# Clearing of the expert table spread over the early attention iterations, with the iteration loop split for the engines that clear and scatter

A Trainium2 kernel in raw Bass, reviewed for correctness before it was run.

## The reference

~~~python
import numpy as np
import jax
import jax.numpy as jnp
def _softmax(x, axis=-1):
    return jax.nn.softmax(x, axis=axis)
def _gelu(x):
    return jax.nn.gelu(x, approximate=True)
def _silu(x):
    return jax.nn.silu(x)
def _sigmoid(x):
    return jax.nn.sigmoid(x)
def _layernorm(x, axis=-1, eps=1e-05):
    m = jnp.mean(x, axis=axis, keepdims=True)
    v = jnp.var(x, axis=axis, keepdims=True)
    return (x - m) / jnp.sqrt(v + eps)
def _scatter_add(tgt, idx, src, axis=0):
    return tgt.at[idx].add(src)
def _segment_sum(src, seg, n):
    return jax.ops.segment_sum(src, seg, n)
kernel_name = 'mk_seq_postln_d1_jaxref_r4_a902ff'
def setup_inputs(seed: int=0):
    np.random.seed(seed)
    _w = jnp.asarray
    def _L0_attn_setup():
        import jax, jax.numpy as jnp
        import numpy as np
        DIM = 256
        N_HEADS = 16
        HEAD_DIM = DIM // N_HEADS
        SCALE = HEAD_DIM ** (-0.5)
        key = jax.random.key(seed)
        k1, k2, k3 = jax.random.split(key, 3)
        x = jax.random.normal(k1, (4, 512, DIM), dtype=jnp.float32)
        w_qkv = jax.random.normal(k2, (DIM, 3 * DIM), dtype=jnp.float32) * DIM ** (-0.5)
        w_proj = jax.random.normal(k3, (DIM, DIM), dtype=jnp.float32) * DIM ** (-0.5)
        b_proj = jnp.zeros((DIM,), dtype=jnp.float32)
        return {'x': x, 'w_qkv': w_qkv, 'w_proj': w_proj, 'b_proj': b_proj}
    _L0_attn_in = _L0_attn_setup()
    def _L0_ffn_setup():
        import jax, jax.numpy as jnp
        import numpy as np
        B, C, D = (2, 512, 256)
        I = 512
        E, K = (8, 2)
        CF = 1.25
        key = jax.random.key(seed)
        k1, k2, k3, k4 = jax.random.split(key, 4)
        scale = 0.02
        return {'hidden_states': jax.random.normal(k1, (B, C, D), jnp.float32), 'Wg': jax.random.normal(k2, (E, D), jnp.float32) * scale, 'W1': jax.random.normal(k3, (E, D, 2 * I), jnp.float32) * scale, 'W2': jax.random.normal(k4, (E, I, D), jnp.float32) * scale}
    _L0_ffn_in = _L0_ffn_setup()
    _d = {'L0_attn_x': _L0_attn_in['x'], 'L0_attn_w_qkv': _L0_attn_in['w_qkv'], 'L0_attn_w_proj': _L0_attn_in['w_proj'], 'L0_attn_b_proj': _L0_attn_in['b_proj'], 'L0_ffn_Wg': _L0_ffn_in['Wg'], 'L0_ffn_W1': _L0_ffn_in['W1'], 'L0_ffn_W2': _L0_ffn_in['W2']}
    _x0 = _d['L0_attn_x']
    _d['L0_attn_x'] = jax.random.normal(jax.random.fold_in(jax.random.key(seed), 1), (32, 512, 256), dtype=_x0.dtype)
    del _x0
    return _d
def reference(L0_attn_x, L0_attn_w_qkv, L0_attn_w_proj, L0_attn_b_proj, L0_ffn_Wg, L0_ffn_W1, L0_ffn_W2):
    def _L0_attn_ref(x, w_qkv, w_proj, b_proj):
        import jax, jax.numpy as jnp
        import numpy as np
        DIM = 256
        N_HEADS = 16
        HEAD_DIM = DIM // N_HEADS
        SCALE = HEAD_DIM ** (-0.5)
        b, s, d = x.shape
        qkv = (x @ w_qkv).reshape(b, s, 3, N_HEADS, HEAD_DIM)
        q, k, v = jnp.moveaxis(qkv, 2, 0)
        scores = jnp.einsum('bqhd,bkhd->bhqk', q, k) * SCALE
        attn = jax.nn.softmax(scores, axis=-1)
        out = jnp.einsum('bhqk,bkhd->bqhd', attn, v).reshape(b, s, d)
        return out @ w_proj + b_proj
    def _L0_ffn_ref(hidden_states, Wg, W1, W2):
        import jax, jax.numpy as jnp
        import numpy as np
        B, C, D = (2, 512, 256)
        I = 512
        E, K = (8, 2)
        CF = 1.25
        Bx, Cx, d = hidden_states.shape
        N = Bx * Cx
        cap = int(N * K * CF / E)
        x = hidden_states.reshape(N, d)
        logits = x @ Wg.T
        top_v, top_i = jax.lax.top_k(logits, K)
        gates = jax.nn.softmax(top_v, axis=-1)
        flat_e = top_i.reshape(N * K)
        gates_f = gates.reshape(N * K)
        tok = jnp.repeat(jnp.arange(N), K)
        onehot = jax.nn.one_hot(flat_e, E, dtype=jnp.int32)
        pos = jnp.cumsum(onehot, axis=0) - 1
        pos_f = jnp.take_along_axis(pos, flat_e[:, None], axis=1)[:, 0]
        keep = pos_f < cap
        pos_safe = jnp.where(keep, pos_f, cap)
        exp_batches = jnp.zeros((E, cap, d), x.dtype).at[flat_e, pos_safe].set(x[tok], mode='drop')
        h = jnp.einsum('ecd,edf->ecf', exp_batches, W1)
        inp, gate = jnp.split(h, 2, axis=-1)
        h = jax.nn.gelu(inp, approximate=False) * gate
        exp_out = jnp.einsum('eci,eid->ecd', h, W2)
        gathered = exp_out[flat_e, jnp.minimum(pos_safe, cap - 1)]
        contrib = jnp.where(keep, gates_f, 0.0)[:, None] * gathered
        out = jax.ops.segment_sum(contrib, tok, num_segments=N)
        return out.reshape(Bx, Cx, d)
    x = L0_attn_x
    x = _layernorm(x + _L0_attn_ref(x, L0_attn_w_qkv, L0_attn_w_proj, L0_attn_b_proj), axis=-1)
    x = _layernorm(x + _L0_ffn_ref(x, L0_ffn_Wg, L0_ffn_W1, L0_ffn_W2), axis=-1)
    return x
_drawn_inputs = setup_inputs
def setup_inputs(seed=0):
    import zlib
    import numpy as np
    out = dict(_drawn_inputs(seed))
    spreads = {'L0_attn_b_proj': (0.0, 0.1)}
    factors = {'L0_ffn_Wg': 3.652, 'L0_ffn_W1': 3.188, 'L0_ffn_W2': 3.181}
    for name, (base, spread) in spreads.items():
        noise = np.random.default_rng([zlib.crc32(name.encode()), seed]).standard_normal(out[name].shape)
        drawn = base * np.exp(spread * noise) if base else spread * noise
        out[name] = jnp.asarray(drawn.astype(out[name].dtype))
    for name, factor in factors.items():
        out[name] = (out[name] * factor).astype(out[name].dtype)
    return out
~~~

## The kernel before

This version passed the check below.

Parts that the change does not touch are left out, as marked.

~~~python
from contextlib import ExitStack
import concourse.bass as bass
from concourse import mybir
P = 128
TILES = 4
SEQ = P * TILES
DIM = 256
KT = DIM // P
HEADS = 16
HD = DIM // HEADS
GROUPS = 4
HG = HEADS // GROUPS
GP = HG * HD
STACK = 4 * HD
AUG = 2
UNITS = HG * TILES
ALL = GROUPS * UNITS
RING = 8
ROWS = 3
EXPERTS = 8
TOPK = 2
FF = 512
FT = FF // P
SCALE = HD ** -0.5
EPS = 1e-5
ROW = DIM + 4
C_ID, C_DIFF, C_G1, C_E0 = DIM, DIM + 1, DIM + 2, DIM + 3
FAR = 1 << 20
F32 = mybir.dt.float32
F32R = mybir.dt.float32r
BF16 = mybir.dt.bfloat16
U32 = mybir.dt.uint32
ALU = mybir.AluOpType
ACT = mybir.ActivationFunctionType
AX = mybir.AxisListType
ROUNDS = [
    (0, 1, "x1T0", -2), (0, 3, "x1T1", -2), (0, 5, "peak3", -1), (0, 7, "turn1", -1), (0, 9, "xT0", 1),
    (0, 11, "logit", -2), (0, 13, "xT1", 1), (0, 15, "logitT", -2),
    (1, 3, "qk0", 1), (1, 5, "peak0", 0), (1, 7, "turn2", -1), (1, 11, "qk1", 1), (1, 15, "qk2", 1),
    (2, 1, "place", -2), (2, 3, "qk3", 1), (2, 5, "peak1", 0), (2, 7, "turn3", -1), (2, 11, "oT0", -1), (2, 13, "oT1", -1),
    (2, 15, "proj0", -1),
    (3, 3, "proj1", -1), (3, 5, "peak2", 0), (3, 7, "turn0", 0), (3, 11, "v0", 1), (3, 15, "v1", 1),
]
NAMES = [r[2] for r in ROUNDS]
OFFSET = {r[2]: r[3] for r in ROUNDS}
AT = {(r[0], r[1]): r[2] for r in ROUNDS}
def wait(engine, sem, value):
    if not isinstance(value, int) or value > 0:
        engine.wait_ge(sem, value)
def settle(engine, sem):
    engine.sem_inc(sem, 1)
def wait_emptied(engine, s_free, bank_and_value):
    bank, value = bank_and_value
    wait(engine, s_free[bank], value)
class Iteration:
    def __init__(self, pair, odd, n_seq):
        self.pair = pair
        self.b = 2 * pair + odd
        self.odd = odd % 2
        self.known = isinstance(pair, int)
        self.n_seq = n_seq
    def on(self, offset):
        return not self.known or 0 <= self.b + offset < self.n_seq
    def rounds_before(self, b, name):
        total = 0
        for c in range(-1, b + 1):
            for n in NAMES:
                if c == b and n == name:
                    return total
                total += 0 <= c + OFFSET[n] < self.n_seq
        return total
    def number(self, name, shift=0):
        if self.known:
            return self.rounds_before(self.b + shift, name), 0
        return (len(NAMES) * (self.odd + shift - 2) + self.rounds_before(2, NAMES[0]) + NAMES.index(name),
                2 * len(NAMES))
    def full(self, name, shift=0):
        known, per_pair = self.number(name, shift)
        return self.pair * per_pair + (known + 1) if per_pair else known + 1
    def bank(self, name):
        return self.number(name)[0] % 2
    def emptied(self, name, shift=0, rounds=0):
        known, per_pair = self.number(name, shift)
        known -= rounds
        value = known // 2 + 1
        return known % 2, (self.pair * (per_pair // 2) + value if per_pair else value)
def iterations(engine, n_seq, body):
    for b in (-1, 0, 1):
        body(Iteration(b // 2, b % 2, n_seq))
    with engine.Fori(1, n_seq // 2 - 1) as pair:
        body(Iteration(pair, 0, n_seq))
        body(Iteration(pair, 1, n_seq))
    for b in range(n_seq - 2, n_seq + 2):
        body(Iteration(b // 2, b % 2, n_seq))
def attention(nc, x, w_qkv, w_proj, b_proj, w_gate, x1_dram, table):
    n_seq = x.shape[0]
    cap = table.shape[0] // EXPERTS
    n_fill = table.shape[0] // SEQ
    x_rows = x.rearrange("b (p t) c -> b p (t c)", t=TILES)
    x1_rows = x1_dram.rearrange("(b p t) c -> b p t c", p=P, t=TILES)
    table_rows = table.rearrange("(n p t) c -> n p (t c)", p=P, t=TILES)
    with ExitStack() as ctx:
        def sb(name, shape, dt=F32):
            return ctx.enter_context(nc.sbuf_tensor(name, shape, dt))
        def psum(name, shape):
            return ctx.enter_context(nc.psum_tensor(name, shape, F32))
        def sem(name):
            return ctx.enter_context(nc.semaphore(name))
        ps_rows = [psum(f"ps_rows{i}", [P, SEQ]) for i in range(ROWS)]
        ps_cols = [psum(f"ps_cols{i}", [P, SEQ]) for i in range(2)]
        ps_pv = psum("ps_pv", [P, SEQ])
        ps_round = [psum(f"ps_round{i}", [P, SEQ]) for i in range(2)]
        ident = sb("ident", [P, P])
        before = sb("before", [P, P], BF16)
        ones = sb("ones", [P, P], BF16)
        half = sb("half", [P, TILES])
        number = sb("number", [P, EXPERTS])
        w_in = sb("w_in", [P, KT, 3 * DIM])
        w_qk_hi = sb("w_qk_hi", [P, KT, 4, P], F32R)
        w_qk_lo = sb("w_qk_lo", [P, KT, 4, P], F32R)
        w_v_hi = sb("w_v_hi", [P, KT, DIM], F32R)
        w_v_lo = sb("w_v_lo", [P, KT, DIM], F32R)
        w_out = sb("w_out", [P, KT, DIM])
        bias = sb("bias", [P, DIM])
        gate_rows = sb("gate_rows", [EXPERTS, DIM])
        gate_t = sb("gate_t", [P, KT, EXPERTS])
        zero_rows = sb("zero_rows", [2 * UNITS, P])
        blank = sb("blank", [P, TILES, ROW])
        xs = sb("xs", [P, TILES, DIM])
        xb = [sb(f"xb{i}", [P, TILES, DIM]) for i in range(2)]
        x_t_hi = sb("x_t_hi", [P, KT, SEQ], F32R)
        x_t_lo = sb("x_t_lo", [P, KT, SEQ], F32R)
        qk_hi = [sb(f"qk_hi{i}", [P, 4, SEQ], F32R) for i in range(2)]
        qk_lo = [sb(f"qk_lo{i}", [P, 4, SEQ], F32R) for i in range(2)]
        v = [sb(f"v{i}", [P, TILES, HEADS, HD + 1]) for i in range(2)]
        q_stack = [sb(f"q_stack{g}", [P, HG, SEQ], F32R) for g in range(GROUPS)]
        k_stack = [sb(f"k_stack{g}", [P, HG, SEQ], F32R) for g in range(GROUPS)]
        peak = [sb(f"peak{i}", [P, UNITS]) for i in range(2)]
        peak_parts = [sb(f"peak_parts{i}", [P, 2 * UNITS], F32R) for i in range(2)]
        peak_rows = [sb(f"peak_rows{i}", [2 * UNITS, P]) for i in range(2)]
        probs = sb("probs", [P, RING, SEQ])
        pv = sb("pv", [P, SEQ])
        rsum = sb("rsum", [P, UNITS])
        o = sb("o", [P, TILES, DIM])
        o_t = sb("o_t", [P, KT, SEQ])
        y = sb("y", [P, TILES, DIM])
        stats = sb("stats", [P, TILES, 6])
# ... lines 148 to 150 left out
        row = [sb(f"row{i}", [P, TILES, ROW]) for i in range(2)]
        x1_t = sb("x1_t", [P, KT, SEQ])
        logit_t = sb("logit_t", [EXPERTS, SEQ])
        logit = sb("logit", [P, TILES, EXPERTS])
        top = sb("top", [P, TILES, 8])
# ... lines 156 to 177 left out
        s_wqk = sem("s_wqk")
        s_blank = sem("s_blank")
        s_gate = sem("s_gate")
        s_fill = sem("s_fill")
        s_x = sem("s_x")
        s_xb = sem("s_xb")
# ... lines 184 to 186 left out
        s_max = sem("s_max")
        s_phi = sem("s_phi")
        s_parts = sem("s_parts")
        s_cols = sem("s_cols")
        s_exp = sem("s_exp")
        s_pv = sem("s_pv")
        s_pvout = sem("s_pvout")
        s_full = sem("s_full")
        s_free = [sem(f"s_free{i}") for i in range(2)]
        s_xhi = sem("s_xhi")
        s_hi = sem("s_hi")
        s_rsum = sem("s_rsum")
        s_bn = sem("s_bn")
        s_pool = sem("s_pool")
        s_x1 = sem("s_x1")
        s_y = sem("s_y")
        s_route = sem("s_route")
        s_lead = sem("s_lead")
        s_slot = sem("s_slot")
        s_scatter = sem("s_scatter")
        s_waited_sp, s_waited_pool = sem("s_waited_sp"), sem("s_waited_pool")
        s_waited_pe, s_waited_dve = sem("s_waited_pe"), sem("s_waited_dve")
        ROUTE = 28
        COUNTED, LED = 15, 16
        block = ctx.enter_context(nc.Block())
        @block.sync
        def _(sp):
            sp.dma_start(xs[:].rearrange("p t c -> p (t c)"), x_rows[0]).then_inc(s_x, 16)
            sp.dma_start(w_in[:], w_qkv.rearrange("(k p) n -> p k n", p=P)).then_inc(s_weights, 16)
            sp.dma_start(w_out[:], w_proj.rearrange("(k p) n -> p k n", p=P)).then_inc(s_weights, 16)
            sp.dma_start(gate_rows[:], w_gate).then_inc(s_weights, 16)
            sp.dma_start(bias[:], b_proj.rearrange("(a n) -> a n", a=1).to_broadcast([P, DIM])).then_inc(s_weights, 16)
            sp.wait_ge(s_zero, 1)
            filled = [0]
            def fill(n):
                for i in range(filled[0], min(filled[0] + n, n_fill)):
                    if i == 0:
                        sp.wait_ge(s_blank, 2)
                    sp.dma_start(table_rows[i], blank[:].rearrange("p t c -> p (t c)")).then_inc(s_fill, 16)
                filled[0] = min(filled[0] + n, n_fill)
            fill(n_fill // 10)
            def body(it):
                b = it.b
                for s in range(4):
                    g, off = (s + 1) % 4, 0 if s < 3 else 1
                    if it.on(off):
                        wait(sp, s_cols, (b + (off - 1)) * 64 + (UNITS * (g + 1)))
                        settle(sp, s_waited_sp)
                        wait_emptied(sp, s_free, it.emptied("qk3", off - 1))
                        if it.known and b + off == 0:
                            sp.wait_ge(s_pad, 3 * g + 3)
                        par = (it.odd + off) % 2
                        m, part = g // 2, slice(GP * (g % 2), GP * (g % 2) + GP)
                        hi, lo = qk_hi[par], qk_lo[par]
                        for r, (a, c) in enumerate([(hi, hi), (lo, hi), (hi, lo), (lo, lo)]):
                            rows = slice(HD * r, HD * r + HD)
                            sp.dma_start(q_stack[g][rows].bitcast(F32), a[part, m, :].bitcast(F32)).then_inc(s_stack[g], 16)
                            sp.dma_start(k_stack[g][rows].bitcast(F32), c[part, 2 + m, :].bitcast(F32)).then_inc(s_stack[g], 16)
                        sp.dma_start(q_stack[g][STACK:STACK + AUG].bitcast(F32), zero_rows[:]).then_inc(s_stack[g], 16)
                    g, off = (s - 1) % 4, 0 if s > 0 else -1
                    if it.on(off):
                        wait_emptied(sp, s_free, it.emptied(f"peak{g}"))
                        sp.dma_start(q_stack[g][STACK:STACK + AUG].bitcast(F32), peak_rows[g % 2][:]).then_inc(s_aug[g], 16)
                    if s == 0 and it.on(-2):
                        wait(sp, s_x1, (b - 1) * TILES)
                        settle(sp, s_waited_sp)
                        sp.dma_start(x1_rows[b - 2], row[it.odd][:, :, 0:DIM]).then_inc(s_y, 16)
                    if s == 3 and it.on(2):
                        sp.wait_ge(s_xb, b + 2)
                        settle(sp, s_waited_sp)
                        sp.wait_ge(s_full, it.full("xT1"))
                        settle(sp, s_waited_sp)
                        sp.dma_start(xs[:].rearrange("p t c -> p (t c)"), x_rows[b + 2]).then_inc(s_x, 16)
                    if it.known and (b, s) >= (-1, 3):
                        fill(n_fill * 9 // 80)
            iterations(sp, n_seq, body)
            sp.wait_ge(s_fill, 16 * n_fill)
            sp.wait_ge(s_y, 16 * n_seq)
        @block.gpsimd
        def _(pool):
            pool.memset(ident[:], 0.0).then_inc(s_const, 1)
            pool.memset(before[:], 1.0).then_inc(s_const, 1)
            pool.memset(ones[:], 1.0).then_inc(s_const, 1)
            pool.memset(half[:], -0.5).then_inc(s_const, 1)
            pool.memset(blank[:], 0.0).then_inc(s_blank, 1)
            pool.iota(number[:], [[1, EXPERTS]], base=0, channel_multiplier=0,
                      allow_small_or_imprecise_dtypes=True).then_inc(s_const, 1)
            pool.iota(token[:], [[1, TILES]], base=0, channel_multiplier=TILES,
                      allow_small_or_imprecise_dtypes=True).then_inc(s_const, 1)
            pool.wait_ge(s_const, 6)
            pool.affine_select(out=ident[:], in_=ident[:], compare_op=ALU.not_equal, fill=1.0, base=0,
                               pattern=[[-1, P]], channel_multiplier=1).then_inc(s_const, 1)
            pool.affine_select(out=before[:], in_=before[:], compare_op=ALU.is_gt, fill=0.0, base=0,
                               pattern=[[1, P]], channel_multiplier=-1).then_inc(s_const, 1)
            pool.wait_ge(s_blank, 1)
            pool.memset(blank[:].bitcast(U32)[:, :, C_ID:C_ID + 1], FAR).then_inc(s_blank, 1)
            for g in range(GROUPS):
                if g == 0:
                    pool.wait_ge(s_blank, 2)
                else:
                    pool.wait_ge(s_pad, 3 * g)
                pool.memset(k_stack[g][STACK:].bitcast(F32), 0.0).then_inc(s_pad, 1)
                pool.wait_ge(s_pad, 3 * g + 1)
                pool.memset(k_stack[g][STACK:STACK + AUG].bitcast(F32), 1.0).then_inc(s_pad, 1)
                pool.wait_ge(s_pad, 3 * g + 2)
                pool.memset(q_stack[g][STACK:].bitcast(F32), 0.0).then_inc(s_pad, 1)
            pool.wait_ge(s_pad, 3 * GROUPS)
            pool.wait_ge(s_weights, 64)
            def body(it):
                b = it.b
                for s in range(4):
                    if s == 3:
                        if it.on(-1):
                            pool.wait_ge(s_bn, 8 * b)
                            settle(pool, s_waited_pool)
                            pool.tensor_scalar(var_eps[:], mv[:, :, 1], EPS, None, ALU.add).then_inc(s_pool, 1)
                            pool.wait_ge(s_pool, 2 * b - 1)
                            pool.tensor_tensor(rstd[:], var_eps[:], half[:], ALU.pow).then_inc(s_pool, 1)
                            pool.wait_ge(s_pool, 2 * b)
                            wait(pool, s_scatter, (b - 2) * (16 * TOPK * TILES))
                            wait(pool, s_y, (b - 2) * 16)
                            settle(pool, s_waited_pool)
                            for t in range(TILES):
                                pool.tensor_scalar(row[1 - it.odd][:, t, 0:DIM], y[:, t, :], mv[:, t, 0:1], rstd[:, t:t + 1],
                                                   ALU.subtract, ALU.mult).then_inc(s_x1, 1)
                        if it.on(1):
                            pool.wait_ge(s_x, 16 * (b + 2))
                            if it.on(-1):
                                wait_emptied(pool, s_free, it.emptied("proj1"))
                            pool.tensor_tensor(xb[(it.odd + 1) % 2][:], xs[:],
                                               bias[:].rearrange("p (a c) -> p a c", a=1).to_broadcast([P, TILES, DIM]),
                                               ALU.add).then_inc(s_xb, 1)
                        if it.on(-2):
                            pool.wait_ge(s_slot, b - 1)
                            pool.wait_ge(s_fill, 16 * n_fill)
                            settle(pool, s_waited_pool)
                            for k in range(TOPK):
                                for t in range(TILES):
                                    c = k * TILES + t
                                    pool.indirect_dma_start(
                                        table, bass.IndirectOffsetOnAxis(ap=slot[:, c:c + 1], axis=0), row[it.odd][:, t, :], None,
                                        bounds_check=table.shape[0] - 1, oob_is_err=False).then_inc(s_scatter, 16)
            iterations(pool, n_seq, body)
            pool.wait_ge(s_scatter, 16 * TOPK * TILES * n_seq)
        @block.tensor
        def _(pe):
            pe.wait_ge(s_weights, 64)
            pe.wait_ge(s_const, 8)
            for k in range(KT):
                last = pe.transpose(ps_round[0][:, k * EXPERTS:(k + 1) * EXPERTS], gate_rows[:, k * P:(k + 1) * P],
                                    ident[0:EXPERTS, 0:EXPERTS])
            last.then_inc(s_gate, 1)
            pe.wait_ge(s_gate, 2)
            pe.wait_ge(s_wqk, 2)
            pe.wait_ge(s_zero, 2)
            def round_(it, name):
                b = it.b
                ps_m = ps_round[it.bank(name)]
                wait_emptied(pe, s_free, it.emptied(name, rounds=2))
                kind, n = name.rstrip("0123"), int(name[-1]) if name[-1].isdigit() else 0
                def result_of(earlier, shift=0):
                    if it.emptied(earlier, shift)[0] != it.bank(name):
                        wait_emptied(pe, s_free, it.emptied(earlier, shift))
                if kind == "peak":
                    pe.wait_ge(s_parts, (b + OFFSET[name]) * GROUPS + (n + 1))
                    last = pe.transpose(ps_m[0:2 * UNITS, 0:P], peak_parts[n % 2][:].bitcast(F32), ident[:])
                elif kind == "xT":
                    pe.wait_ge(s_x, 16 * (b + 2))
                    for t in range(TILES):
                        last = pe.transpose(ps_m[:, t * P:(t + 1) * P], xs[:, t, n * P:(n + 1) * P], ident[:])
                elif kind == "qk":
                    if n == 0:
                        result_of("xT1")
                    for k in range(KT):
                        for p, (w, tok) in enumerate([(w_qk_hi, x_t_hi), (w_qk_hi, x_t_lo), (w_qk_lo, x_t_hi)]):
                            last = pe.matmul(ps_m[:], w[:, k, n, :], tok[:, k, :], start=k + p == 0,
# ... lines 363 to 397 left out
                elif kind == "logitT":
                    result_of("logit")
                    settle(pe, s_waited_pe)
                    for t in range(TILES):
                        last = pe.transpose(ps_m[:, t * EXPERTS:(t + 1) * EXPERTS], logit_t[:, t * P:(t + 1) * P],
                                            ident[0:EXPERTS, 0:EXPERTS])
                else:
                    pe.wait_ge(s_route, (b - 2) * ROUTE + COUNTED)
                    pe.matmul(ps_m[:, 0:EXPERTS], before[:], row_count[:], start=True, stop=False)
                    last = pe.matmul(ps_m[:, 0:EXPERTS], ones[:], carry[:], start=False, stop=True)
                last.then_inc(s_full, 1)
            def body(it):
                b = it.b
                for s in range(4):
                    for j in range(UNITS):
                        if it.on(0):
                            if j == 0:
                                pe.wait_ge(s_stack[s], (b + 1) * (16 * 9))
                            n = s * UNITS + j
                            last_use = n - ROWS if n >= ROWS else (ALL - 1 - (ALL - 1 - n) % ROWS) - ALL
                            wait(pe, s_max, b * ALL + (last_use + 1))
                            t, h = j % TILES, j // TILES
                            pe.matmul(ps_rows[n % ROWS][:], q_stack[s][:, h, t * P:(t + 1) * P],
                                      k_stack[s][:, h, :], start=True, stop=True).then_inc(s_rows, 1)
                        g, off = (s + 2) % 4, -1 if s < 2 else 0
                        if it.on(off):
                            if j == 0:
# ... lines 425 to 429 left out
                        if j % HG == 1:
                            t = j // HG - 1
                            g, off = ((s + 2) % 4, -1 if s < 2 else 0) if t >= 0 else ((s + 1) % 4, -1 if s < 3 else 0)
                            t %= TILES
                            if it.on(off):
# ... lines 435 to 442 left out
                        name = AT.get((s, j))
                        if name and it.on(OFFSET[name]):
                            round_(it, name)
            iterations(pe, n_seq, body)
        @block.scalar
        def _(act):
            def body(it):
# ... lines 450 to 455 left out
                def empty(s, j):
                    name = AT.get((s, j))
                    if name and it.on(OFFSET[name]):
                        ps_m = ps_round[it.bank(name)]
                        kind, n = name.rstrip("0123"), int(name[-1]) if name[-1].isdigit() else 0
                        if kind == "peak":
                            beta = b + OFFSET[name]
                            if n >= 2:
                                act.wait_ge(s_aug[n - 2], (beta + 1) * 16)
                            else:
                                wait(act, s_aug[n + 2], beta * 16)
                            copy_out(name, peak_rows[n % 2][:], ps_m[0:2 * UNITS, 0:P])
# ... lines 468 to 482 left out
                for s in range(4):
                    for j in range(UNITS):
                        if j == 2:
                            g, off = (s + 1) % 4, -1 if s < 3 else 0
                            if it.on(off):
                                act.wait_ge(s_pv, (b + off) * 16 + (4 * g + 4))
                                before_ = {0: ("turn0", -1), 1: ("turn1", 0), 2: ("turn2", 0), 3: ("turn3", 0)}[s]
                                if not it.known or (it.b + off) * 4 + g > 0:
                                    act.wait_ge(s_full, it.full(*before_))
                                act.copy(pv[:], ps_pv[:]).then_inc(s_pvout, 1)
                        if j:
                            empty(s, j - 1)
                        g, off = (s + 2) % 4, -1 if s < 2 else 0
                        if it.on(off):
                            if j % HG == 0:
# ... lines 498 to 501 left out
                        if j == UNITS - 1:
                            empty(s, j)
                        if s == 2 and j == 2 and it.on(-2):
                            act.wait_ge(s_route, (b - 2) * ROUTE + LED)
                            act.activation(e_lead[:], lead[:], ACT.Exp).then_inc(s_lead, 1)
            iterations(act, n_seq, body)
        @block.vector
        def _(dve):
# ... lines 510 to 531 left out
            def body(it):
# ... lines 533 to 631 left out
                def route_slots():
                    linked()
                    link(dve.tensor_scalar(over[:], pos[:], float(cap), float(FAR), ALU.is_ge, ALU.mult))
                    link(dve.scalar_tensor_tensor(slot_f[:], chosen[:].rearrange("p k t -> p (k t)"), float(cap),
                                                  pos[:], ALU.mult, ALU.add))
                def route_sum():
# ... lines 638 to 641 left out
                def route_gates(n):
# ... lines 643 to 649 left out
                    elif n == 2:
                        link(dve.tensor_tensor(row[it.odd][:, :, C_G1], e_lead[:], g0[:], ALU.mult))
                    else:
                        link(dve.tensor_tensor(row[it.odd][:, :, C_DIFF], g0[:], row[it.odd][:, :, C_G1], ALU.subtract))
                        dve.tensor_copy(row[it.odd][:, :, C_E0], chosen[:, 0, :])
                        link(dve.tensor_copy(row[it.odd][:].bitcast(U32)[:, :, C_ID], token[:]))
                        linked()
                        dve.tensor_scalar(token[:], token[:], float(SEQ), None, ALU.add).then_inc(s_slot, 1)
                norm = {(3, 0): (project, 0), (3, 3): (statistics, 0), (3, 4): (aggregates, 0),
                        (3, 5): (project, 1), (3, 6): (statistics, 1), (3, 7): (aggregates, 1)}
# ... lines 660 to 665 left out
                for s in range(4):
                    for j in range(UNITS):
                        if (s, j) in route and it.on(-2):
                            route[s, j][0](*route[s, j][1:])
                        if it.on(0):
# ... lines 671 to 674 left out
                            dve.tensor_reduce(peak[s % 2][:, j:j + 1], ps_rows[n % ROWS][:], AX.X, ALU.max,
                                              negate=True).then_inc(s_max, 1)
                        g, off = (s - 1) % 4, 0 if s > 0 else -1
                        if j in (1, 2) and it.on(off):
                            parts = peak_parts[g % 2]
                            if j == 1:
                                if not it.known or (b + off, g) >= (0, 2):
                                    dve.wait_ge(s_full, it.full(f"peak{(g - 2) % 4}", -1 if g in (0, 3) else 0))
                                dve.wait_ge(s_max, b * ALL + s * UNITS)
                                dve.tensor_copy(parts[:, 0:UNITS], peak[g % 2][:]).then_inc(s_phi, 1)
                            else:
                                dve.wait_ge(s_phi, b * GROUPS + s)
                                dve.tensor_tensor(parts[:, UNITS:], peak[g % 2][:], parts[:, 0:UNITS].bitcast(F32),
                                                  ALU.subtract).then_inc(s_parts, 1)
                        if j in (8, 9) and it.on(-1 if s < 3 else 0):
                            (turn_sums if j == 8 else turn)(f"turn{(s + 1) % 4}", (s + 1) % 4)
                        low = {(1, 5): 0, (1, 13): 1, (2, 0): 2, (2, 5): 3}
                        if it.on(1) and (s, j) in low:
                            low_part(low[s, j])
                        if it.on(1) and s == 0 and j in (11, 15):
                            low_x((j - 11) // 4)
                        if (s, j) in norm and it.on(-1):
                            norm[s, j][0](norm[s, j][1])
            iterations(dve, n_seq, body)
def experts(nc, table, w1, w2, x1_dram):
    cap = table.shape[0] // EXPERTS
    per = cap // SEQ
    n_chunks = EXPERTS * per
    n_tokens = x1_dram.shape[0]
    assert cap % SEQ == 0 and per % 2 == 0 and EXPERTS % 2 == 0 and EXPERTS > 4 and per > 2
    chunk_rows = table.rearrange("(n p t) c -> n p (t c)", p=P, t=TILES)
    w1_rows = w1.rearrange("e (k p) f -> e p k f", p=P)
    w2_rows = w2.rearrange("e (k p) d -> e p k d", p=P)
    with ExitStack() as ctx:
        def sb(name, shape, dt=F32):
            return ctx.enter_context(nc.sbuf_tensor(name, shape, dt))
        def psum(name, shape):
            return ctx.enter_context(nc.psum_tensor(name, shape, F32))
        def sem(name):
            return ctx.enter_context(nc.semaphore(name))
        ps_turn = [psum(f"ps_turn{i}", [P, SEQ]) for i in range(KT)]
        ps_hid = [psum(f"ps_hid{i}", [P, 2, SEQ]) for i in range(2)]
        ps_out = psum("ps_out", [P, TILES, DIM])
        ident = sb("ident_e", [P, P])
        rows = [sb(f"rows{i}", [P, TILES, ROW]) for i in range(2)]
        x_hi = [sb(f"x_hi{i}", [P, KT, SEQ], F32R) for i in range(2)]
        x_lo = [sb(f"x_lo{i}", [P, KT, SEQ], F32R) for i in range(2)]
        raw1 = sb("raw1", [P, KT, 2 * FF])
        raw2 = sb("raw2", [P, FT, DIM])
# ... lines 724 to 726 left out
        w2_lo = [sb(f"w2_lo{i}", [P, FT, DIM], F32R) for i in range(2)]
        act_in = [sb(f"act_in{i}", [P, SEQ]) for i in range(2)]
        hid = [sb(f"hid{i}", [P, SEQ]) for i in range(2)]
        h_hi = [sb(f"h_hi{i}", [P, FT, SEQ], F32R) for i in range(2)]
        h_lo = [sb(f"h_lo{i}", [P, FT, SEQ], F32R) for i in range(2)]
        out = [sb(f"out{i}", [P, TILES, DIM]) for i in range(2)]
        gate = [sb(f"gate{i}", [P, TILES]) for i in range(2)]
# ... lines 734 to 756 left out
        W_PIECES = 3
        ADDED = 16 * TILES
        class Chunk:
            def __init__(self, e, par, lead, half, odd, last=False):
                self.e, self.par, self.lead, self.half, self.odd, self.last = e, par, lead, half, odd, last
                self.n = half * 2 + odd
                self.first = isinstance(half, int) and self.n == 0
                self.final_expert = isinstance(e, int) and e == EXPERTS - 1
        def chunks(engine, body):
            halves = per // 2
            def expert(e, par, final=False):
                for odd in range(2):
                    body(Chunk(e, par, True, e * halves, odd))
                with engine.Fori(1, halves - 1 if final else halves) as i:
                    for odd in range(2):
                        body(Chunk(e, par, False, e * halves + i, odd))
                if final:
                    for odd in range(2):
                        body(Chunk(e, par, False, e * halves + halves - 1, odd, last=True))
            expert(0, 0)
            expert(1, 1)
            with engine.Fori(1, EXPERTS // 2 - 1) as pair:
                expert(pair * 2, 0)
                expert(pair * 2 + 1, 1)
            expert(EXPERTS - 2, 0)
            expert(EXPERTS - 1, 1, final=True)
# ... lines 783 to 787 left out
        def _(sp):
# ... lines 789 to 796 left out
            def body(k):
                if k.lead and k.odd and not k.final_expert:
                    sp.wait_ge(s_w, k.e * W_PIECES + W_PIECES)
                    settle(sp, s_waited_sp)
# ... lines 801 to 810 left out
        def _(pool):
            pool.memset(ident[:], 0.0).then_inc(s_ident, 1)
            pool.wait_ge(s_ident, 1)
            pool.affine_select(out=ident[:], in_=ident[:], compare_op=ALU.not_equal, fill=1.0, base=0,
                               pattern=[[-1, P]], channel_multiplier=1).then_inc(s_ident, 1)
            def add_out(buf, n):
# ... lines 817 to 819 left out
                for t in range(TILES):
                    pool.indirect_dma_start(
                        x1_dram, bass.IndirectOffsetOnAxis(ap=token[buf][:, t:t + 1], axis=0), out[buf][:, t, :], None,
                        bounds_check=n_tokens - 1, oob_is_err=False, compute_op=ALU.add).then_inc(s_add, 16)
            def body(k):
                if not k.first:
                    add_out(1 - k.odd, k.n - 1)
                if k.lead and k.odd and not k.final_expert:
                    pool.wait_ge(s_raw, k.e * 32 + 64)
                    wait(pool, s_out, k.e * per)
                    settle(pool, s_waited_pool)
                    for i, (raw, hi, lo) in enumerate(pieces(1 - k.par)):
# ... lines 832 to 837 left out
        def _(pe):
# ... lines 839 to 870 left out
            def body(k):
                if not (k.last and k.odd):
                    pe.wait_ge(s_rows[1 - k.odd], (k.half + (k.odd + 1)) * 16)
                    turn(1 - k.odd, k.n + 1)
                if k.lead and not k.odd:
                    pe.wait_ge(s_w, k.e * W_PIECES + W_PIECES)
                pe.wait_ge(s_xlo, k.n * KT + KT)
                hidden(k, 0)
                hidden(k, 1)
                if not k.first:
                    output(1 - k.par if k.lead and not k.odd else k.par, 1 - k.odd, k.n - 1)
                hidden(k, 2)
# ... lines 883 to 973 left out
def final_norm(nc, y_dram, out_dram):
    RING_Y = 4
# ... lines 976 to 978 left out
    with ExitStack() as ctx:
        def sb(name, shape, dt=F32):
            return ctx.enter_context(nc.sbuf_tensor(name, shape, dt))
        def sem(name):
            return ctx.enter_context(nc.semaphore(name))
# ... lines 984 to 998 left out
        s_waited_pool, s_waited_dve = sem("s_waited_pool_f"), sem("s_waited_dve_f")
        def rings(engine, body):
            for r in range(RING_Y):
                body(r, r, 0)
# ... lines 1003 to 1062 left out
def transformer_layer(nc, x, w_qkv, w_proj, b_proj, w_gate, w1, w2, out):
    n_tokens = x.shape[0] * x.shape[1]
    cap = n_tokens * TOPK * 5 // 4 // EXPERTS
    x1 = nc.dram_tensor("x1", [n_tokens, DIM], F32).ap()
    table = nc.dram_tensor("expert_rows", [EXPERTS * cap, ROW], F32).ap()
# ... lines 1068 to 1070 left out
_INS = ["L0_attn_x", "L0_attn_w_qkv", "L0_attn_w_proj", "L0_attn_b_proj", "L0_ffn_Wg", "L0_ffn_W1", "L0_ffn_W2"]
def kernel(**inputs):
# ... lines 1073 to 1077 left out
    for name in _INS:
        a = _np.ascontiguousarray(inputs[name])
        arrays[f"in_{name}"] = a
        args.append(nc.dram_tensor(f"in_{name}", a.shape, mybir.dt.from_np(a.dtype), kind="ExternalInput").ap())
    shape = inputs["L0_attn_x"].shape
    args.append(nc.dram_tensor("out_0", shape, F32, kind="ExternalOutput").ap())
# ... lines 1084 to 1087 left out
~~~

## The change

The blank rows of the expert table were stored in bursts around the start of the attention phase, and every scatter waited for all of them. The new code clears one 512-row chunk of every expert in each of the first `per` iterations, two stores per stage. The scatter of a sequence waits only for the chunks its tokens can reach, since a sequence adds at most 512 rows to one expert. To do this the sync and Pool engines run the steady loop as two loops, one that fills and one that does not.

~~~diff
--- before.py
+++ after.py
@@ -52,9 +52,10 @@
 def wait_emptied(engine, s_free, bank_and_value):
     bank, value = bank_and_value
     wait(engine, s_free[bank], value)
 class Iteration:
-    def __init__(self, pair, odd, n_seq):
+    def __init__(self, pair, odd, n_seq, filling=False):
+        self.filling = filling
         self.pair = pair
         self.b = 2 * pair + odd
         self.odd = odd % 2
         self.known = isinstance(pair, int)
@@ -83,20 +84,23 @@
         known, per_pair = self.number(name, shift)
         known -= rounds
         value = known // 2 + 1
         return known % 2, (self.pair * (per_pair // 2) + value if per_pair else value)
-def iterations(engine, n_seq, body):
+def iterations(engine, n_seq, body, fills=2):
     for b in (-1, 0, 1):
-        body(Iteration(b // 2, b % 2, n_seq))
-    with engine.Fori(1, n_seq // 2 - 1) as pair:
-        body(Iteration(pair, 0, n_seq))
-        body(Iteration(pair, 1, n_seq))
+        body(Iteration(b // 2, b % 2, n_seq, b >= 0))
+    for first, end in ((1, fills // 2), (fills // 2, n_seq // 2 - 1)):
+        if first < end:
+            with engine.Fori(first, end) as pair:
+                for odd in (0, 1):
+                    body(Iteration(pair, odd, n_seq, end == fills // 2))
     for b in range(n_seq - 2, n_seq + 2):
         body(Iteration(b // 2, b % 2, n_seq))
 def attention(nc, x, w_qkv, w_proj, b_proj, w_gate, x1_dram, table):
     n_seq = x.shape[0]
     cap = table.shape[0] // EXPERTS
-    n_fill = table.shape[0] // SEQ
+    per = cap // SEQ
+    assert cap % SEQ == 0 and per % 2 == 0 and per <= n_seq - 2
     x_rows = x.rearrange("b (p t) c -> b p (t c)", t=TILES)
     x1_rows = x1_dram.rearrange("(b p t) c -> b p t c", p=P, t=TILES)
     table_rows = table.rearrange("(n p t) c -> n p (t c)", p=P, t=TILES)
     with ExitStack() as ctx:
@@ -216,16 +220,8 @@
             sp.dma_start(w_out[:], w_proj.rearrange("(k p) n -> p k n", p=P)).then_inc(s_weights, 16)
             sp.dma_start(gate_rows[:], w_gate).then_inc(s_weights, 16)
             sp.dma_start(bias[:], b_proj.rearrange("(a n) -> a n", a=1).to_broadcast([P, DIM])).then_inc(s_weights, 16)
             sp.wait_ge(s_zero, 1)
-            filled = [0]
-            def fill(n):
-                for i in range(filled[0], min(filled[0] + n, n_fill)):
-                    if i == 0:
-                        sp.wait_ge(s_blank, 2)
-                    sp.dma_start(table_rows[i], blank[:].rearrange("p t c -> p (t c)")).then_inc(s_fill, 16)
-                filled[0] = min(filled[0] + n, n_fill)
-            fill(n_fill // 10)
             def body(it):
                 b = it.b
                 for s in range(4):
                     g, off = (s + 1) % 4, 0 if s < 3 else 1
@@ -256,12 +252,16 @@
                         settle(sp, s_waited_sp)
                         sp.wait_ge(s_full, it.full("xT1"))
                         settle(sp, s_waited_sp)
                         sp.dma_start(xs[:].rearrange("p t c -> p (t c)"), x_rows[b + 2]).then_inc(s_x, 16)
-                    if it.known and (b, s) >= (-1, 3):
-                        fill(n_fill * 9 // 80)
-            iterations(sp, n_seq, body)
-            sp.wait_ge(s_fill, 16 * n_fill)
+                    if it.filling:
+                        if it.known:
+                            sp.wait_ge(s_blank, 2)
+                        for e in (2 * s, 2 * s + 1):
+                            sp.dma_start(table_rows[b + e * per],
+                                         blank[:].rearrange("p t c -> p (t c)")).then_inc(s_fill, 16)
+            iterations(sp, n_seq, body, per)
+            sp.wait_ge(s_fill, 16 * EXPERTS * per)
             sp.wait_ge(s_y, 16 * n_seq)
         @block.gpsimd
         def _(pool):
             pool.memset(ident[:], 0.0).then_inc(s_const, 1)
@@ -317,17 +317,17 @@
                                                bias[:].rearrange("p (a c) -> p a c", a=1).to_broadcast([P, TILES, DIM]),
                                                ALU.add).then_inc(s_xb, 1)
                         if it.on(-2):
                             pool.wait_ge(s_slot, b - 1)
-                            pool.wait_ge(s_fill, 16 * n_fill)
+                            pool.wait_ge(s_fill, (b - 1) * (16 * EXPERTS) if it.filling else 16 * EXPERTS * per)
                             settle(pool, s_waited_pool)
                             for k in range(TOPK):
                                 for t in range(TILES):
                                     c = k * TILES + t
                                     pool.indirect_dma_start(
                                         table, bass.IndirectOffsetOnAxis(ap=slot[:, c:c + 1], axis=0), row[it.odd][:, t, :], None,
                                         bounds_check=table.shape[0] - 1, oob_is_err=False).then_inc(s_scatter, 16)
-            iterations(pool, n_seq, body)
+            iterations(pool, n_seq, body, per)
             pool.wait_ge(s_scatter, 16 * TOPK * TILES * n_seq)
         @block.tensor
         def _(pe):
             pe.wait_ge(s_weights, 64)
~~~

## The check

The check is the build for the chip, then a run in the instruction-level simulator with its race detector on. The run must end, and the outputs must be finite and agree with the reference within bounds. The ways it can end:

A. it passes
B. a data race: two accesses to the same memory (SBUF, PSUM or DRAM) that nothing orders, a PSUM bank conflict among them
C. a semaphore race: a wait that different increments can meet, or an increment or clear that is not ordered with a wait and can change what the wait sees
D. deadlock or hang: instructions wait on each other for ever, whether the build finds the cycle, the simulator stops, or the run times out
E. NaN or inf turns up in an output or on the way
F. wrong values: finite, but they differ from the reference by more than the check allows
G. a read of memory that was never written or still holds another tile's data, or an access out of bounds
H. the build refuses the kernel: no space, an operand or instruction that the hardware rules do not allow, or a check of the builder such as low-precision accumulation
I. the chip stops the program with an error

## The review, before the run

**Sizes.** There are 32 sequences and 16384 tokens, so `cap` is 5120, `per` is 10 and the table has 80 chunks. The new assert holds: 5120 = 10·512, 10 is even, and 10 ≤ 30.

**Loop split.** With `fills=10` the loops cover pairs 1..4 (b = 2..9, filling) and 5..14 (b = 10..29, not filling). The peeled b = 0 and 1 also fill; b = -1 and 30..33 do not. With the default `fills=2` the first loop is empty, and the second has `end` 15 against `fills // 2` 1, so no loop trip fills. The bodies and the round numbering, which depend on pair and parity, are unchanged. The experts phase already runs several `Fori` loops in sequence on one engine.

**Coverage.** `table_rows[b + e * per]` for b = 0..9 and e = 0..7 names chunks 0..79 once each. Stage s takes experts 2s and 2s+1, so an iteration makes 8 stores and adds 128 to `s_fill`. The total is 1280, equal to `16 * EXPERTS * per`. The largest dynamic index is 79, in bounds. No table row reaches the experts phase unwritten.

**Scatter after fill.** At iteration b, Pool scatters sequence b-2. Top-2 experts are distinct, so sequences 0..b-2 give one expert at most 512·(b-1) rows, which lie in its chunks 0..b-2. The wait `(b - 1) * (16 * EXPERTS)` is the count from fill iterations 0..b-2. It is 128 at b = 2 and 1024 at b = 9; from b = 10 the wait is for all 1280. Positions past `cap` become out-of-range slots and are dropped. No blank row can land on a scattered row if the wait means what it counts.

**Partial count on a shared DMA semaphore.** By the `s_fill` count alone, sync may have fills of b-1 and b in flight while Pool waits for those through b-2. The Trainium skill's DMA page warns that increments of a later DMA can fill an earlier count. On silicon this is a weakness in principle. However, the passing version already has this form: `wait(pool, s_y, (b - 2) * 16)` can run after sync has issued the store of sequence b-2, with no `s_y` wait in sync between the stores. Both are equal-shaped stores from one queue, so the check evidently accepts that form, unless other waits in that version already order the stores. The needed fills were also issued about two iterations earlier.

**Fill beside scatter.** This place deserves the least trust. Before, no scatter began until every fill had landed. Now the `s_fill` wait leaves sync's stores to chunks b-1, b and later unordered with Pool's `indirect_dma_start` on `table`. The actual rows are disjoint. A detector that charges the scatter with the whole table would report a race. The earlier version's eight unordered scatters on one Pool queue show that those scatters are accepted, but no fill was in flight beside them.

**Blank source.** Known filling iterations wait `s_blank >= 2` before the stores. Loop trips follow those waits in sync's program order, and nothing writes `blank` later. Removing the early fill takes away no other needed order: the stack DMAs keep their `s_pad` and `s_zero` waits.

**Deadlock.** Pool at b needs fills through b-2; at b = 10 it needs them through 9. Sync at b = 9, stage 3, needs `s_xb >= 11`, which Pool raises in iteration 9 before that iteration's scatter. There is no cycle. The final sync wait of 1280 is reachable.

**Build.** The new wait is an affine expression in the pair register, like those already there. The store address has the same form as `x1_rows[b - 2]`. The filling loop adds 16 dynamic store addresses on sync; the tensor engine already lowers far more register expressions per trip. There is no new SBUF, PSUM or semaphore allocation.

**Numerics.** Arithmetic and routing are untouched.

A 0.64, B 0.20, C 0.07, D 0.02, E 0.01, F 0.02, G 0.01, H 0.02, I 0.01.

Forecast: A

## The result

The version passed the check.

## Why

The run passed, so no finding of the check stands against the new order. The reasons below come from counting the printed code. No run with a part left out is shown.

**Which rows a scatter can reach.** In iteration `b` Pool scatters sequence `b - 2`. The `b - 1` sequences up to it put at most 512·(b - 1) rows in one expert, since a token's two experts differ. Those rows lie in that expert's chunks 0 to b - 2. `table_rows[b + e * per]` clears chunk `b` of each expert in iteration `b`, so those chunks are cleared in iterations 0 to b - 2.

**The count.** Each filling iteration makes four stages of two stores, which is 128 on `s_fill`. Pool waits for `(b - 1) * (16 * EXPERTS)`, the sum over iterations 0 to b - 2: 128 at b = 2 and 1024 at b = 9. From b = 10 it waits for 1280, which is all 80 stores. With `(b - 2)` instead, this wait alone would not keep sequence b - 2 from writing chunk b - 2 while its blank store was in flight, and that store could erase a token row (not run).

**How early the wait can be met.** Later stores may already be in flight, so the count alone does not name the stores. Another line helps. In the same stage, before the scatter, Pool runs `pool.wait_ge(s_x, 16 * (b + 2))`. That needs the load of `x_rows[b + 1]`, which sync issues in stage 3 of iteration b - 1, after every fill of iteration b - 2. No further load can be counted, because sync first waits for `s_xb`, which Pool raises after this wait. So every needed fill was issued before a load that has since completed.

**Fill beside scatter.** The fills Pool has not waited for go to chunks b - 1 and above; the scatter reaches chunks up to b - 2. The rows are disjoint however far sync runs ahead. By the printed waits it can be at most in stage 3 of iteration b + 1, before that stage's fills, because `sp.wait_ge(s_xb, b + 2)` holds each stage 3 for Pool.

**Both engines must split the loop.** Suppose `per` had been passed to sync only. Pool at b = 2 would then wait for 1280 before its scatter. Sync would stop at the latest in stage 3 of b = 3, at `s_xb` >= 5, which Pool raises only in its iteration 3. By then 24 + 6 stores have been issued, 480 on `s_fill`, so both would wait for ever (not run).

**Coverage and source.** The loops cover b = 2 to 9 and 10 to 29, and the peeled b = 0 and 1 also fill. All 80 chunks are cleared once. The known iterations wait for `s_blank` at 2 before their stores, and the loop trips come after them in sync's program order. A loop that ended one pair early would leave 16 chunks uncleared and make the wait for 1280 unreachable (not run).

**Not settled.** The pass does not show whether the race detector resolves the actual scattered rows, nor whether it accepted the `s_fill` wait because of the `s_x` link, because of queue order, or because it does not examine this form.

## On a chip

The Trainium skill's DMA page says that with several DMAs on one semaphore an early count can be filled by a later DMA, so the `s_fill` wait alone does not prove the needed stores landed. The same page says an engine's semaphore write lands only after that engine's earlier writes; the fills and the `xs` load each have 128 partitions outermost, which by its rule uses all 16 engines, so the completed load should cover the fills issued before it. That is an inference from the page and the code, not run on a chip.

## The review in hindsight

The forecast was right. What decided it was tying the table's geometry to the count: "sequences 0..b-2 give one expert at most 512·(b-1) rows, which lie in its chunks 0..b-2", set beside the 128 increments per filling iteration. Checking the deadlock at b = 9 and 10 closed another way to fail.

Two steps were weaker than the code allowed. The shared semaphore was closed by precedent, "so the check evidently accepts that form", and by the fills being "issued about two iterations earlier". Pool's own `pool.wait_ge(s_x, 16 * (b + 2))` gives a firmer reason, since the load it waits for is issued by sync after all the needed fills.

The review's paragraph on the partial count put only "fills of b-1 and b in flight", though its next paragraph says "b-1, b and later". By the printed waits sync can already have issued the fills of iteration b + 1 up to stage 2. The rows stay disjoint because those fills go to higher chunks still, the count still rests on Pool's `s_x` wait, and the 20 per cent on a data race was a fair doubt about the detector.

## What to carry to other kernels

When one wait for everything is replaced by a wait that grows each trip, work out the furthest row the consumer can touch in that trip and check that the count covers exactly the stores up to it. Then check that every engine whose waits depend on the phase splits its loop at the same trip, and that the last full count can be reached. The Trainium skill's DMA page warns that a partial count on a shared DMA semaphore does not name which DMAs landed, so look for a second wait that does, or give each slot its own semaphore.
